# A change to a kernel

A Trainium2 kernel in raw Bass. Each change is traced through the code before it is run; then its result is given, and at the end why.

## The kernel

This version passes the check below. Parts that the changes do not touch are left out, as marked.

~~~python
from contextlib import ExitStack
import concourse.bass as bass
from concourse import mybir
F32 = mybir.dt.float32
F16 = mybir.dt.float16
I32 = mybir.dt.int32
U32 = mybir.dt.uint32
ACT = mybir.ActivationFunctionType
ALU = mybir.AluOpType
AX = mybir.AxisListType.X
P = 128
D = 256
C = D // P
HEADS, HD = 16, 16
MAGIC = 1.5 * 2.0 ** 23
SW = 256.0
# ... lines 17 to 22 left out
        self.sem, self.start = sem, start
def gated_flamingo(nc, a, out, stage=99):
    T = a["x"].shape[0]
    NT = T // P
# ... lines 27 to 31 left out
    EI = a["dn0"].shape[1]
    EG = 2 * EI
    EC = EI // 2
    SI = a["sdn0"].shape[0]
    SG = 2 * SI
    SCH = SG // P
    SFULL = SI // P
# ... lines 39 to 45 stand in the diff
        def sb(name, shape, dt=F32):
            return ctx.enter_context(nc.sbuf_tensor("sb_" + name, shape, dt))
        def sem(name):
            return ctx.enter_context(nc.semaphore(name))
        PS = ctx.enter_context(nc.psum_tensor("PS", [P, 8, 512], F32))
        x_sb = sb("x_sb", [P, NT, D])
        idf = sb("idf", [P, P])
# ... lines 53 to 65 left out
        EXP_COLS = 16 * (2 * C * EG + 2 * 2 * D)
        region = sb("region", [P, EXP_COLS], F16)
        reg32 = region[:, :].bitcast(F32)
        half = EXP_COLS // 2
        GU = (region[:, half:half + 8 * 4 * EG // 1].rearrange("p (e h c n) -> p e h c n", e=8, h=2, c=C),
              region[:, 0:16 * 4 * EG].rearrange("p (e h c n) -> p e h c n", e=16, h=2, c=C))
        DN = (region[0:EC, half + 8 * 4 * EG:EXP_COLS].rearrange("p (e h c n) -> p e h c n", e=8, h=2, c=2),
              region[0:EC, 16 * 4 * EG:EXP_COLS].rearrange("p (e h c n) -> p e h c n", e=16, h=2, c=2))
        sgu = sb("sgu", [P, 2, C, SG], F16)
        sdn = sb("sdn", [P, 2, SFULL + 1, D], F16)
        stg = sb("stg", [P, 4, 2 * EG])
        xnT = sb("xnT", [P, 2, C, T], F16)
# ... lines 78 to 97 left out
        wk1 = sb("wk1", [P, 4, 512])
        wkh = sb("wkh", [P, 8, 512], F16)
        w0_as_f32 = wa0[:, :, :, :].rearrange("p h c n -> p (h c n)").bitcast(F32)
        xg = w0_as_f32.rearrange("p (r d) -> p r d", d=D)
# ... lines 102 to 110 left out
        slotu = sb("slotu", [P, 4, NT], U32)
        wsel = sb("wsel", [P, 4, NT])
        sgate = sb("sgate", [P, NT])
        texp = sb("texp", [1, max(NS)], I32)
        texpf = sb("texpf", [1, max(NS)])
        phase = sem("phase")
# ... lines 117 to 123 left out
        shared_ready = [sem(f"shared_ready{l}") for l in range(2)]
        experts_ready = [sem(f"experts_ready{l}") for l in range(2)]
        shared_used = sem("shared_used"); experts_used = sem("experts_used")
# ... lines 127 to 130 left out
        def steps(eng, total, unroll, lead, tail, fn):
            rounds = (total - lead - tail) // unroll
            for s in range(lead):
                fn(0, s)
            with eng.Fori(0, rounds) as i:
                for s in range(unroll):
                    fn(i * unroll, lead + s)
            for s in range(lead + rounds * unroll, total):
                fn(0, s)
        def at_least(eng, s, base, n):
            if isinstance(base, int) and base + n <= 0:
                return
            assert isinstance(base, int) or n > 0, "a wait on a register's value has to be positive"
            if isinstance(s, Count):
                s, n = s.sem, n + s.start
            if isinstance(base, int):
                if base + n > 0:
                    eng.wait_ge(s, base + n)
            else:
                eng.wait_ge(s, base + n)
        def meet(eng, n):
            eng.drain().then_inc(phase, 1)
            eng.wait_ge(phase, 3 * n)
        w0f, w1f, ctxf = reg32[:, 0:2560], reg32[:, 2560:4608], reg32[:, 4608:5632]
        rwf = [reg32[:, 5632:5632 + C * 9], reg32[:, 5664:5664 + C * 17]]
        def inside(base, s, lo, hi):
            return not isinstance(base, int) or lo <= base + s < hi
# ... lines 158 to 169 left out
        def stats(t):
            xt = x_sb[:, t, :] if isinstance(t, int) else x_sb[:, t, :].rearrange("p o d -> p (o d)")
            m = mv[:, t, :] if isinstance(t, int) else mv[:, t, :].rearrange("p o d -> p (o d)")
            nc.vector.bn_stats(bst[:, :], xt)
            nc.vector.drain()
            nc.vector.bn_aggr(mv1[:, :], bst[:, :])
            nc.vector.drain()
            nc.vector.tensor_copy(m, mv1[:, :])
        def stats_end(n):
            nc.vector.drain()
            nc.vector.tensor_scalar(ve[:, :], mv[:, :, 1], LN_EPS, None, ALU.add).then_inc(stats_ready, 1)
        def mm3(out_, lhs, rhs, more=False, begun=False):
            for c in range(C):
                for n, (i, j) in enumerate(HL):
                    last = nc.tensor.matmul(out_, lhs(i, c), rhs(j, c), start=(c == 0 and n == 0 and not begun),
                                            stop=(c == C - 1 and n == 2 and not more))
            return last
        KSH = SFULL + 1
        BLK = T // 512
        def both(name, *first):
            s = sem(name)
            return Count(s, 0), Count(s, first[0])
# ... lines 192 to 198 left out
        r_exp = both("r_exp", 1)
        r_sel = both("r_sel", 1)
        r_count = both("r_count", 1)
        r_slots = both("r_slots", 1)
        s_gu = both("s_gu", BLK * KSH)
        s_silu = both("s_silu", BLK * KSH)
        s_h = both("s_h", BLK * KSH)
        s_hh = both("s_hh", BLK * KSH)
# ... lines 207 to 227 stand in the diff
            for t in range(NT + 1):
                if t < NT:
                    at_least(pe, r_xn[l], 0, t + 1)
                    if t >= 2:
                        at_least(pe, r_xl[l], 0, t - 1)
                    for c in range(C):
                        last = nc.tensor.transpose(PS[:, t % 2, c * P:(c + 1) * P], xnf[:, t, c * P:(c + 1) * P], idf[:, :])
                    last.then_inc(r_xT[l].sem, 1)
                if t >= 1:
# ... lines 237 to 240 left out
                    mm3(PS[:, 2 + (t - 1) % 2, 0:n], lambda i, c: xnT[:, i, c, (t - 1) * P:t * P],
                        lambda j, c: rw[l][:, j, c, :]).then_inc(r_lg[l].sem, 1)
            at_least(pe, r_sel[l], 0, 1)
            cnt = PS[:, 0, 0:(NT + 1) * E[l]]
            nc.tensor.matmul(cnt, tri[:, :], selm[:, :, 0:E[l]], start=True, stop=False, skip_group_check=True)
            for t in range(NT):
                last = nc.tensor.matmul(PS[:, 0, (t + 1) * E[l]:(NT + 1) * E[l]], ones_h[:, :],
# ... lines 248 to 254 stand in the diff
                nc.scalar.activation(xnT[:, 0, :, t * P:(t + 1) * P],
                                     PS[:, t % 2, 0:D].rearrange("p (c n) -> p c n", c=C), ACT.Copy).then_inc(r_xh[l].sem, 1)
# ... lines 257 to 263 stand in the diff
            for t in range(NT + 2):
                if t < NT:
                    nc.vector.tensor_scalar(xnf[:, t, :], x_sb[:, t, :], mv[:, t, 0:1], rstd[:, t:t + 1],
                                            ALU.subtract, ALU.mult).then_inc(r_xn[l].sem, 1)
                if 1 <= t <= NT:
                    at_least(dve, r_xh[l], 0, t)
                    s = slice((t - 1) * P, t * P)
                    nc.vector.tensor_tensor(xnT[:, 1, :, s], PS[:, (t - 1) % 2, 0:D].rearrange("p (c n) -> p c n", c=C),
                                            xnT[:, 0, :, s], ALU.subtract).then_inc(r_xl[l].sem, 1)
# ... lines 273 to 280 left out
            nc.vector.tensor_tensor(ex[:, :, 0:n], L, bc(sm[:, 0, :], n), ALU.subtract).then_inc(r_shift[l].sem, 1)
# ... lines 282 to 335 left out
            for k in range(k_):
                nc.vector.scalar_tensor_tensor(hot, R, float(k), slotv[:, :, 0:n], ALU.is_equal, ALU.mult)
                dve.drain()
                nc.vector.tensor_reduce(slotk[:, k, :], hot, AX, ALU.add)
                dve.drain()
            nc.vector.tensor_copy(slotu[:, 0:k_, :], slotk[:, 0:k_, :])
            w = wk1[:, :, :].rearrange("p a b -> p (a b)")[0:1, 0:NS[l] * n].rearrange("p (j e) -> p j e", e=n)
            nc.vector.tensor_tensor(w, bc(tileno[:, 0:NS[l]], n), sm[0:1, 5:6, 0:n].broadcast_to([1, NS[l], n]), ALU.is_ge)
            dve.drain()
            nc.vector.tensor_reduce(texpf[:, 0:NS[l]], w, AX, ALU.add)
# ... lines 346 to 367 stand in the diff
            for t in range(NT):
                for k in range(TOPK[l]):
# ... lines 370 to 561 stand in the diff
        q_int = sem("q_int"); q_T = sem("q_T"); q_ready = sem("q_ready")
        h_qk = sem("h_qk"); h_max = sem("h_max"); h_exp = sem("h_exp"); h_int = sem("h_int"); h_pT = sem("h_pT")
        h_pc = sem("h_pc"); h_pv = sem("h_pv")
# ... lines 565 to 622 left out
        def quantise(dve, x_, y_, s_, r_, n, scale=1.0):
# ... lines 624 to 635 left out
        def attn1_keys_dve(dve):
# ... lines 637 to 652 left out
            for t in range(KT):
# ... lines 654 to 664 left out
                kk = wkh[:, 4 + t, :].rearrange("p (h i d) -> p h i d", i=2, d=HD)
                nc.vector.tensor_copy(kk[:, :, 0, :], k3)
                dve.drain()
                nc.vector.tensor_tensor(kk[:, :, 1, :], k3, kk[:, :, 0, :], ALU.subtract).then_inc(p_kq, 1)
        def row_of(base, s, ap):
            if isinstance(base, int):
                return ap[:, base + s]
            v = ap[:, bass.ds(base + s, 1)]
# ... lines 673 to 679 stand in the diff
                for c in range(C):
                    last = nc.tensor.transpose(PS[:, 7, c * P:(c + 1) * P], q_row[:, c * P:(c + 1) * P], idf[:, :])
                last.then_inc(q_xT, 1)
            def query_products(tb, ts):
                at_least(pe, q_xl, tb, ts + 1)
                mm3(PS[:, 7, 0:D], lambda i, c: q_hl[:, i, c * P:(c + 1) * P],
# ... lines 686 to 738 left out
            def step(base, s):
# ... lines 740 to 753 left out
                if inside(base, ts, 1, NT + 1):
# ... lines 755 to 757 left out
                        project(base, ts - 1)
            queries(0, 0)
            query_products(0, 0)
# ... lines 761 to 767 stand in the diff
            n = (NT - 3) // 2
            with eng.Fori(0, n) as i:
                for s in range(2 * PAIRS, 4 * PAIRS):
                    step(i * 2, s)
            for s in range(2 * PAIRS, (NT - 2 * n + 1) * PAIRS + 1):
# ... lines 773 to 779 stand in the diff
                nc.scalar.activation(q_hl[:, 0, :], PS[:, 7, 0:D], ACT.Copy).then_inc(q_xh, 1)
            def query_copies(tb, ts):
                at_least(act, q_T, tb, ts + 1)
                nc.scalar.activation(q_iT[ts % 2].rearrange("p g n -> p (g n)"), PS[:, 7, :].bitcast(F16)[:, 0:2 * D],
                                     ACT.Copy).then_inc(q_ready, 1)
            def exponentials(base, s):
# ... lines 786 to 789 left out
                for h in range(2):
                    head = 2 * pair + h
                    last = nc.scalar.activation(h_e[u][:, h, :], PS[:, 2 * u + h, :], ACT.Exp, bias=h_nb[u][:, h:h + 1],
                                                scale=q_s[v][:, head:head + 1], accum_out=o_sum[v][:, head:head + 1])
                last.then_inc(h_exp, 1)
            def copies(base, s):
# ... lines 796 to 798 left out
                nc.scalar.activation(h_T[u].rearrange("p a b -> p (a b)"), PS[:, 4 + u, :].bitcast(F16),
                                     ACT.Copy).then_inc(h_pc, 1)
            def output_high(tb, ts):
                at_least(act, o_T, tb, ts + 1)
                at_least(act, o_y, tb, ts)
                for c in range(C):
                    last = nc.scalar.activation(o_hl[:, 0, c * P:(c + 1) * P], PS[:, 7, c * P:(c + 1) * P], ACT.Copy,
                                                scale=sv[:, c:c + 1])
                last.then_inc(o_hi, 1)
            def step(base, s):
# ... lines 809 to 813 left out
                if inside(base, ts, 0, NT - 1):
# ... lines 815 to 817 left out
                        query_copies(base, ts + 1)
                if inside(base, ts, 1, NT + 1) and pair == 6:
                    output_high(base, ts - 1)
# ... lines 821 to 830 stand in the diff
                nc.vector.tensor_scalar(q_row, row_of(tb, ts, x_sb), row_of(tb, ts, mv)[:, 0:1],
                                        row_of(tb, ts, rstd)[:, 0:1] if not isinstance(tb, int) else rstd[:, tb + ts:tb + ts + 1],
                                        ALU.subtract, ALU.mult).then_inc(q_xn, 1)
            def queries_low(tb, ts):
                at_least(dve, q_xh, tb, ts + 1)
                at_least(dve, q_ps, tb, ts)
                nc.vector.tensor_tensor(q_hl[:, 1, :], PS[:, 7, 0:D], q_hl[:, 0, :], ALU.subtract).then_inc(q_xl, 1)
            def query_integers(tb, ts):
# ... lines 839 to 846 left out
                nc.vector.tensor_scalar(q_i.rearrange("p (h i d) -> p h i d", i=2, d=HD),
                                        q_t.rearrange("p (h d) -> p h d", d=HD).unsqueeze(2).broadcast_to([P, HEADS, 2, HD]),
                                        MAGIC, -MAGIC, ALU.add, ALU.add).then_inc(q_int, 1)
# ... lines 850 to 860 left out
            def integers(base, s):
# ... lines 862 to 864 left out
                nc.vector.tensor_scalar(h_p[u], h_e[u], MAGIC, -MAGIC, ALU.add, ALU.add).then_inc(h_int, 1)
# ... lines 866 to 882 left out
            def update(tb, ts):
                at_least(dve, o_y, tb, ts + 1)
                xt = row_of(tb, ts, x_sb)
                nc.vector.scalar_tensor_tensor(xt, PS[:, 7, 0:D], tgw[:, 1:2], xt, ALU.mult, ALU.add)
                dve.drain()
                nc.vector.tensor_tensor(xt, xt, bp[:, :], ALU.add).then_inc(o_x, 1)
# ... lines 889 to 913 left out
                        query_integers(base, ts + 1)
            queries(0, 0)
            queries_low(0, 0)
# ... lines 917 to 923 stand in the diff
                         a["ctxT"].rearrange("(c p) n -> p c n", c=C)).then_inc(ld_ctx, 16)
            sp.dma_start(w0f.rearrange("p (c n) -> p c n", c=C),
                         a["wa0"].rearrange("(c p) n -> p c n", c=C)).then_inc(ld_w0, 16)
            sp.dma_start(x_sb[:, :, :], a["x"].rearrange("(t p) d -> p t d", p=P)).then_inc(ld_x, 16)
            sp.dma_start(g4[:, 0:2], a["g_xattn"].rearrange("(o n) -> o n", o=1).broadcast_to([P, 2])).then_inc(ld_small, 16)
            sp.dma_start(g4[:, 2:4], a["g_ffn"].rearrange("(o n) -> o n", o=1).broadcast_to([P, 2])).then_inc(ld_small, 16)
            for dst, name in ((bq, "bq"), (bk, "bk"), (bp, "bp")):
                sp.dma_start(dst[:, :], a[name].rearrange("(o n) -> o n", o=1).broadcast_to([P, D])).then_inc(ld_small, 16)
            sp.dma_start(bv[:, :], a["bvT"]).then_inc(ld_small, 16)
            sp.dma_start(bg[:, :], a["bgT"]).then_inc(ld_small, 16)
# ... lines 934 to 938 left out
            if stage >= 3:
                sp.wait_ge(const_ready, 1)
                for l in range(2):
                    v = xs[l].rearrange("(p r) d -> p r d", p=P)
                    sp.dma_start(v, zero[:, :].unsqueeze(1).broadcast_to([P, NS[l], D])).then_inc(zeroed[l], 16)
# ... lines 944 to 947 left out
            def load_layer(l, r0):
# ... lines 949 to 956 left out
                def two_experts(base, s):
                    for k in range(2):
                        e = base * 2 + 2 * s + k if isinstance(base, int) else bass.ds(base * 2 + (2 * s + k), 1)
                        ge = a[f"gu{l}"][e] if isinstance(base, int) else a[f"gu{l}"][e, :, :].rearrange("o h n -> (o h) n")
                        de = a[f"dn{l}"][e] if isinstance(base, int) else a[f"dn{l}"][e, :, :].rearrange("o h n -> (o h) n")
                        load(2 * k, (base, r0 + 2 + s), ge.rearrange("(c p) n -> p c n", c=C), 2 * EG)
                        load(2 * k + 1, (base, r0 + 2 + s), de.rearrange("(c p) n -> p c n", c=2), 2 * D, EC)
                steps(sp, E[l] // 2, 1, 0, 0, two_experts)
            if stage >= 3:
                load_layer(0, 0)
                ffn_dma(sp, 0)
            if stage >= 6:
# ... lines 969 to 979 stand in the diff
            pl.wait_ge(stg_loaded[slot], seen)
            w = stg[0:rows, slot, 0:cols]
            s = swb[0:rows, 0:1].broadcast_to([rows, cols])
            nc.gpsimd.tensor_tensor(hi, w, s, ALU.mult)
            nc.gpsimd.tensor_tensor(w, w, s, ALU.mult)
            pl.drain()
            return nc.gpsimd.tensor_tensor(lo, w, hi, ALU.subtract).then_inc(stg_split[slot], 1)
        def split_layer(pl, l, r0):
            if l == 1:
                pl.wait_ge(shared_used, 1)
# ... lines 990 to 997 left out
            pl.drain().then_inc(shared_ready[l], 1)
            if l == 1:
                pl.wait_ge(experts_used, 1)
# ... lines 1001 to 1006 left out
            pl.drain().then_inc(experts_ready[l], 1)
        @block.gpsimd
        def _(pl):
# ... lines 1010 to 1018 left out
            pl.drain()
# ... lines 1020 to 1029 left out
            pl.drain()
# ... lines 1031 to 1033 left out
            pl.drain().then_inc(const_ready, 1)
            for n in range(1 if stage < 2 else 2 if stage < 4 else 3 if stage < 5 else 4):
# ... lines 1036 to 1041 left out
                pl.wait_ge(stats_ready, n + 1)
# ... lines 1043 to 1048 left out
        def _(act):
            act.wait_ge(ld_ctx, 16)
            nc.scalar.activation(ctxT[:, 0].rearrange("p c n -> p (c n)"), ctxf, ACT.Copy).then_inc(hi_done, 1)
            act.wait_ge(ld_w0, 16)
            nc.scalar.activation(wa0[:, 0].rearrange("p c n -> p (c n)"), w0f, ACT.Copy, scale=SW).then_inc(hi_done, 1)
            act.wait_ge(ld_w1, 16)
            nc.scalar.activation(wa1[:, 0].rearrange("p c n -> p (c n)"), w1f, ACT.Copy, scale=SW).then_inc(hi_done, 1)
            act.wait_ge(ld_rw, 32)
            for l in range(2):
                nc.scalar.activation(rw[l][:, 0].rearrange("p c n -> p (c n)"), rwf[l], ACT.Copy, scale=SW).then_inc(hi_done, 1)
            act.wait_ge(ld_small, 112)
            nc.scalar.activation(tg[:, :], g4[:, :], ACT.Tanh).then_inc(tg_ready, 1)
            for t in range(KT):
# ... lines 1062 to 1067 left out
                nc.scalar.activation(wkh[:, 2 * u, 0:D], PS[:, u, D:2 * D], ACT.Copy, scale=1 / SW).then_inc(kv_parts, 1)
                act.wait_ge(kv_k, t + 1)
                nc.scalar.activation(wkh[:, 2 * u + 1, 0:D], wk1[:, 2 * u + 1, 0:D], ACT.Copy).then_inc(kv_kh, 1)
                for b in (2 * t, 2 * t + 1):
                    act.wait_ge(sum_f, b + 1)
                    nc.scalar.activation(KV[:, 0, b].rearrange("p m k e -> p (m k e)"), la_t[b % 2],
                                         ACT.Copy).then_inc(sum_hi, 1)
            meet(act, 1)
            if stage >= 1:
                def batch(base, s):
                    u = s % 2
                    if inside(base, s, 0, NB):
                        at_least(act, a_xT, base, s + 1)
                        nc.scalar.activation(la_xh, PS[:, 0, :], ACT.Copy).then_inc(a_xh, 1)
# ... lines 1082 to 1092 left out
                        nc.scalar.activation(la_ph, la_phi, ACT.Copy).then_inc(a_phih, 1)
                    if inside(base, s, 1, NB + 1):
# ... lines 1095 to 1099 left out
                        nc.scalar.activation(la_oh, la_og, ACT.Copy).then_inc(a_ogh, 1)
# ... lines 1101 to 1113 left out
        def _(dve):
            nc.vector.memset(z_eps[:, :], Z_EPS)
            dve.wait_ge(hi_done, 1)
            nc.vector.tensor_tensor(ctxT[:, 1].rearrange("p c n -> p (c n)"), ctxf,
                                    ctxT[:, 0].rearrange("p c n -> p (c n)"), ALU.subtract).then_inc(lo_done, 1)
# ... lines 1119 to 1130 left out
            for t in range(KT):
                u = t % 2
                dve.wait_ge(kv_parts, t + 1)
                nc.vector.scalar_tensor_tensor(wk1[:, 2 * u + 1, 0:D], wk1[:, 2 * u, 0:D], 1.0, wk1[:, 2 * u, D:2 * D],
                                               ALU.min, ALU.add).then_inc(kv_k, 1)
# ... lines 1136 to 1154 left out
            if stage >= 1:
                dve.wait_ge(rstd_ready, 1)
                def normalise(base, s):
                    at_least(dve, a_xT, base, s - 1)
                    for i in range(2):
                        row = 2 * (s % 2) + i
                        if isinstance(base, int):
                            t = 2 * (base + s) + i
                            xt, m, r = x_sb[:, t, :], mv[:, t, 0:1], rstd[:, t:t + 1]
                        else:
                            t = bass.ds(base * 2 + (2 * s + i), 1)
                            xt, m, r = x_sb[:, t, :].rearrange("p o d -> p (o d)"), mv[:, t, 0], rstd[:, t]
                        last = nc.vector.tensor_scalar(xnf[:, row, :], xt, m, r, ALU.subtract, ALU.mult)
                    last.then_inc(a_xn, 1)
                def batch(base, s):
# ... lines 1170 to 1181 left out
                    if inside(base, s, 1, NB + 1):
# ... lines 1183 to 1195 left out
                        for i in range(2):
                            t = 2 * b + i if b is not None else bass.ds(base * 2 + (2 * (s - 1) + i), 1)
                            xt = x_sb[:, t, :] if b is not None else x_sb[:, t, :].rearrange("p o d -> p (o d)")
# ... lines 1199 to 1348 left out
~~~

## The check

Each version is built for the chip and then run in the instruction-level simulator with its race detector on. The run must end, and the outputs must be finite and agree with the reference within bounds. A version can fail by a data race, a semaphore race, a deadlock, NaN or inf, wrong values, a read of memory that it has not written, or a refusal by the build. The simulator fills memory that was never written with NaN and refuses most reads of bytes that still belong to an earlier tile. The race detector takes semaphore waits and drains, with what follows from them, as order. Queue order serves between TensorE's matmuls and transposes, except in the row-tile case below; on another engine it does not order a compute instruction's write after an earlier compute instruction's read, whatever the distance. It also counts as data races, when nothing orders them, two engines on one PSUM bank and 32-partition quadrant, reads included; two matmuls from different row tiles of one tiling mode into one bank and quadrant; and two Pool instructions in which different Q7 cores both read or both write the same 16 partitions, the cores being counted from each operand's start partition. A wait on an engine's compute instruction covers its earlier compute instructions. Most reads of SBUF or PSUM bytes last written under another tensor's name are refused, padding included.

## Change 1, to the kernel above

~~~diff
--- before.py
+++ after.py
@@ -39,7 +39,8 @@
     SREM = SI - SFULL * P
     E = (a["gu0"].shape[0], a["gu1"].shape[0])
     TOPK = (2, 4)
-    NS = tuple((T * TOPK[l] + E[l] * (P - 1)) // P for l in range(2))
+    NG = tuple(((T * TOPK[l] + E[l] * (P - 1)) // P + 1) // 2 for l in range(2))
+    NS = tuple(2 * n for n in NG)
     xs = [nc.dram_tensor(f"expert_in_{l}", [NS[l] * P, D], F32, kind="Internal").ap() for l in range(2)]
     ys = [nc.dram_tensor(f"expert_out_{l}", [NS[l] * P, D], F32, kind="Internal").ap() for l in range(2)]
     with ExitStack() as ctx:
@@ -207,21 +208,22 @@
         s_hl = both("s_hl", BLK * KSH)
         s_d = both("s_d", BLK * KSH)
         s_accr = both("s_accr", BLK)
-        e_xT = both("e_xT", NS[0])
-        e_xh = both("e_xh", NS[0])
-        e_xl = both("e_xl", NS[0])
-        e_gu = both("e_gu", NS[0])
-        e_silu = both("e_silu", NS[0])
-        e_h = both("e_h", NS[0])
-        e_hT = both("e_hT", NS[0])
-        e_hh = both("e_hh", NS[0])
-        e_hl = both("e_hl", NS[0])
-        e_d = both("e_d", NS[0])
-        e_y = both("e_y", NS[0])
-        e_ld = list(zip(*(both(f"e_ld{u}", 16 * ((NS[0] + 1 - u) // 2)) for u in range(2))))
-        e_st = list(zip(*(both(f"e_st{u}", 16 * ((NS[0] + 1 - u) // 2)) for u in range(2))))
-        c_ld = list(zip(*(both(f"c_ld{r}", 16 * len(range(r, NT * TOPK[0], 6))) for r in range(6))))
-        c_used = both("c_used", NT * TOPK[0])
+        e_xT = both("e_xT", NG[0])
+        e_xh = both("e_xh", NG[0])
+        e_xl = both("e_xl", NG[0])
+        e_gu = both("e_gu", NG[0])
+        e_silu = both("e_silu", NG[0])
+        e_h = both("e_h", NG[0])
+        e_hT = both("e_hT", NG[0])
+        e_hh = both("e_hh", NG[0])
+        e_hl = both("e_hl", NG[0])
+        e_d = both("e_d", NG[0])
+        e_y = both("e_y", NG[0])
+        e_ld = list(zip(*(both(f"e_ld{u}", 16 * (NG[0] // 2)) for u in range(2))))
+        e_st = list(zip(*(both(f"e_st{u}", 16 * (NG[0] // 2)) for u in range(2))))
+        RING = (4, 2)
+        c_ld = list(zip(*(both(f"c_ld{r}", 16 * TOPK[0] * NT // RING[0]) for r in range(RING[0]))))
+        c_used = both("c_used", NT)
         scattered = both("scattered", 16 * NT * TOPK[0])
         def route_pe(pe, l):
             n = E[l] + 1
@@ -248,7 +250,7 @@
                                         selm[:, t:t + 1, 0:E[l]].broadcast_to([P, NT - t, E[l]]),
                                         start=False, stop=(t == NT - 1), skip_group_check=True)
             last.then_inc(r_count[l].sem, 1)
-            meet(pe, 3 + 5 * l)
+            meet(pe, 3 + 4 * l)
         def route_act(act, l):
             for t in range(NT):
                 at_least(act, r_xT[l], 0, t + 1)
@@ -257,7 +259,7 @@
             at_least(act, r_shift[l], 0, 1)
             nc.scalar.activation(ex[:, :, 0:E[l]], ex[:, :, 0:E[l]], ACT.Exp)
             nc.scalar.activation(sm[:, 1, :], lg[:, :, E[l]], ACT.Exp, scale=-1.0).then_inc(r_exp[l].sem, 1)
-            meet(act, 3 + 5 * l)
+            meet(act, 3 + 4 * l)
         def route_dve(dve, l):
             n, k_ = E[l], TOPK[l]
             dve.wait_ge(rstd_ready, 2 + 2 * l)
@@ -346,22 +348,23 @@
             dve.drain()
             nc.vector.tensor_scalar(texp[:, 0:NS[l]], texpf[:, 0:NS[l]], float(n - 1), None, ALU.min)
             dve.drain().then_inc(r_slots[l].sem, 1)
-            meet(dve, 3 + 5 * l)
-        def tile_rows(ap, base, s):
-            v = ap.rearrange("(t p) d -> t p d", p=P)
+            meet(dve, 3 + 4 * l)
+        def group_rows(ap, base, s):
+            v = ap.rearrange("(g n p) d -> g p n d", p=P, n=2)
             return v[base + s] if isinstance(base, int) else \
-                v[bass.ds(base + s, 1), :, :].rearrange("o p d -> (o p) d")
+                v[bass.ds(base + s, 1), :, :, :].rearrange("o p n d -> (o p) n d")
         def ffn_dma(sp, l):
             at_least(sp, scattered[l], 0, 16 * NT * TOPK[l])
-            def slot_tile(base, s):
+            def group(base, s):
                 u = s % 2
-                if inside(base, s, 0, NS[l]):
+                if inside(base, s, 0, NG[l]):
                     at_least(sp, e_xT[l], base, s - 1)
-                    sp.dma_start(xg[:, u, :], tile_rows(xs[l], base, s)).then_inc(e_ld[l][u].sem, 16)
-                if inside(base, s, 2, NS[l] + 2):
+                    sp.dma_start(xg[:, 2 * u:2 * u + 2, :], group_rows(xs[l], base, s)).then_inc(e_ld[l][u].sem, 16)
+                if inside(base, s, 2, NG[l] + 2):
                     at_least(sp, e_y[l], base, s - 1)
-                    sp.dma_start(tile_rows(ys[l], base, s - 2), xg[:, 2 + u, :]).then_inc(e_st[l][u].sem, 16)
-            steps(sp, NS[l] + 2, 2, 2, 2, slot_tile)
+                    sp.dma_start(group_rows(ys[l], base, s - 2), xg[:, 4 + 2 * u:6 + 2 * u, :])\
+                        .then_inc(e_st[l][u].sem, 16)
+            steps(sp, NG[l] + 2, 2, 2, 2, group)
         def ffn_pool(pl, l):
             at_least(pl, r_slots[l], 0, 1)
             pl.wait_ge(zeroed[l], 16)
@@ -370,192 +373,189 @@
                     nc.gpsimd.indirect_dma_start(xs[l][:, :], bass.IndirectOffsetOnAxis(ap=slotu[:, k, t:t + 1], axis=0),
                                                  xnf[:, t, :], None).then_inc(scattered[l].sem, 16)
             for u in range(2):
-                at_least(pl, e_st[l][u], 0, 16 * ((NS[l] + 1 - u) // 2))
-            for n in range(NT * TOPK[l]):
-                t, k, r = n // TOPK[l], n % TOPK[l], n % 6
-                if n >= 6:
-                    at_least(pl, c_used[l], 0, n - 5)
-                nc.gpsimd.indirect_dma_start(xg[:, 4 + r, :], None, ys[l][:, :],
-                                             bass.IndirectOffsetOnAxis(ap=slotu[:, k, t:t + 1], axis=0))\
-                    .then_inc(c_ld[l][r].sem, 16)
+                at_least(pl, e_st[l][u], 0, 16 * (NG[l] // 2))
+            for t in range(NT):
+                r = t % RING[l]
+                at_least(pl, c_used[l], 0, t + 1 - RING[l])
+                for k in range(TOPK[l]):
+                    nc.gpsimd.indirect_dma_start(xg[:, r * TOPK[l] + k, :], None, ys[l][:, :],
+                                                 bass.IndirectOffsetOnAxis(ap=slotu[:, k, t:t + 1], axis=0))\
+                        .then_inc(c_ld[l][r].sem, 16)
+        HALF = BLK // 2 * KSH
+        def halves(half, fn):
+            for s in range(half * HALF, (half + 1) * HALF + 1):
+                fn(s, s < (half + 1) * HALF, s > half * HALF)
         def ffn_pe(pe, l):
-            pe.wait_ge(shared_ready[l], 1)
-            def shared_step(base, s):
+            def shared_step(s, front, back):
                 u, k, b = s % 2, s % KSH, s // KSH
-                q6 = base * KSH
-                if inside(base, b, 0, BLK):
-                    at_least(pe, s_h[l], q6, s - 1)
-                    lo_ = (base + b) * 512 if isinstance(base, int) else None
-                    rhs = (lambda j, c: xnT[:, j, c, lo_:lo_ + 512]) if lo_ is not None else \
-                        (lambda j, c: xnT[:, j, c, bass.ds(base * 512 + b * 512, 512)])
+                if front:
+                    at_least(pe, s_h[l], 0, s - 1)
                     for h in range(2 if k < SFULL else 1):
-                        last = mm3(PS[:, 2 * u + h, :], lambda i, c: sgu[:, i, c, (2 * k + h) * P:(2 * k + h + 1) * P], rhs)
+                        last = mm3(PS[:, 2 * u + h, :], lambda i, c: sgu[:, i, c, (2 * k + h) * P:(2 * k + h + 1) * P],
+                                   lambda j, c: xnT[:, j, c, b * 512:(b + 1) * 512])
                     last.then_inc(s_gu[l].sem, 1)
-                if inside(base, s, 1, 10 ** 6):
+                if back:
                     kd, v = (s - 1) % KSH, (s - 1) % 2
                     r = P if kd < SFULL else SREM
-                    at_least(pe, s_hh[l], q6, s)
-                    at_least(pe, s_hl[l], q6, s)
+                    at_least(pe, s_hh[l], 0, s)
+                    at_least(pe, s_hl[l], 0, s)
                     if kd == 0:
-                        at_least(pe, s_accr[l], base, (s - 1) // KSH)
+                        at_least(pe, s_accr[l], 0, (s - 1) // KSH)
                     for i in range(4):
                         for n, (h, j) in enumerate(HL):
                             last = nc.tensor.matmul(PS[:, 4 + i, 0:D], wkh[0:r, 2 * h + v, i * P:(i + 1) * P],
                                                     sdn[0:r, j, kd, :], start=(kd == 0 and n == 0),
                                                     stop=(kd == KSH - 1 and n == 2))
                     last.then_inc(s_d[l].sem, 1)
-            blocks(pe, shared_step)
-            pe.drain().then_inc(shared_used, 1)
-            meet(pe, 4 + 5 * l)
+            pe.wait_ge(shared_ready[l], 1)
+            halves(0, shared_step)
             pe.wait_ge(experts_ready[l], 1)
             at_least(pe, r_slots[l], 0, 1)
+            at_least(pe, s_accr[l], 0, BLK // 2)
             def transposes(base, s):
                 at_least(pe, e_ld[l][s % 2], base * 8, 16 * (s // 2 + 1))
-                at_least(pe, e_xl[l], base, s - 1)
-                for c in range(C):
-                    last = nc.tensor.transpose(PS[:, s % 2, c * P:(c + 1) * P], xg[:, s % 2, c * P:(c + 1) * P], idf[:, :])
+                for n in range(2):
+                    for c in range(C):
+                        last = nc.tensor.transpose(PS[:, 4 + s % 2, (2 * n + c) * P:(2 * n + c + 1) * P],
+                                                   xg[:, 2 * (s % 2) + n, c * P:(c + 1) * P], idf[:, :])
                 last.then_inc(e_xT[l].sem, 1)
-            def expert(base, s):
-                j = slice(base + s, base + s + 1) if isinstance(base, int) else bass.ds(base + s, 1)
-                return pe.value_load(texp[0:1, j], min_val=0, max_val=E[l] - 1)
-            def slot_tile(base, s):
+            def experts(base, s):
+                j = slice(2 * (base + s), 2 * (base + s) + 2) if isinstance(base, int) else bass.ds(base * 2 + 2 * s, 2)
+                return nc.values_load_multi_w_load_instructions(
+                    texp[0:1, j], [mybir.EngineType.PE], min_val=0, max_val=E[l] - 1,
+                    skip_runtime_bounds_check_because="the table's entries are clamped to E - 1 where it is written")[1]
+            def group(base, s):
                 u = s % 2
-                if inside(base, s, 0, NS[l]):
-                    e = expert(base, s)
-                    at_least(pe, e_xh[l], base, s + 1)
+                if inside(base, s, 0, NG[l] - 1):
+                    transposes(base, s + 1)
+                if inside(base, s, 0, NG[l]):
+                    e = experts(base, s)
                     at_least(pe, e_xl[l], base, s + 1)
-                    at_least(pe, e_h[l], base, s - 1)
-                    mm3(PS[:, 2 + u, 0:EG], lambda i, c: wkh[:, u, i * D + c * P:i * D + (c + 1) * P],
-                        lambda h, c: GU[l][:, bass.ds(e, 1), h, c, :].rearrange("p o n -> p (o n)")).then_inc(e_gu[l].sem, 1)
-                    if inside(base, s, 0, NS[l] - 1):
-                        transposes(base, s + 1)
-                if inside(base, s, 1, NS[l] + 1):
-                    v = (s - 1) % 2
-                    e = expert(base, s - 1)
-                    at_least(pe, e_hh[l], base, s)
-                    at_least(pe, e_hl[l], base, s)
-                    at_least(pe, e_y[l], base, s - 2)
-                    mm3(PS[:, 6 + v, 0:D], lambda i, c: wkh[0:EC, 2 + v, i * D + c * P:i * D + (c + 1) * P],
-                        lambda h, c: DN[l][:, bass.ds(e, 1), h, c, :].rearrange("p o n -> p (o n)")).then_inc(e_d[l].sem, 1)
-                if inside(base, s, 0, NS[l]):
-                    at_least(pe, e_h[l], base, s + 1)
-                    at_least(pe, e_hl[l], base, s - 1)
-                    for c in range(C):
-                        last = nc.tensor.transpose(PS[0:EC, 4 + u, c * P:(c + 1) * P],
-                                                   wk1[:, 2 + u, c * EC:(c + 1) * EC], idf[:, :])
+                    for n in range(2):
+                        last = mm3(PS[:, 2 * u + n, 0:EG], lambda i, c: wkh[:, 2 * u + i, (2 * n + c) * P:(2 * n + c + 1) * P],
+                                   lambda h, c: GU[l][:, bass.ds(e[n], 1), h, c, :].rearrange("p o n -> p (o n)"))
+                    last.then_inc(e_gu[l].sem, 1)
+                at_least(pe, e_y[l], base, s - 2)
+                if inside(base, s, 1, NG[l] + 1):
+                    at_least(pe, e_h[l], base, s)
+                    for n in range(2):
+                        for c in range(C):
+                            last = nc.tensor.transpose(PS[0:EC, 6, (2 * n + c) * P:(2 * n + c + 1) * P],
+                                                       wk1[:, 3 - u, n * EI + c * EC:n * EI + (c + 1) * EC], idf[:, :])
                     last.then_inc(e_hT[l].sem, 1)
+                if inside(base, s, 2, NG[l] + 2):
+                    e = experts(base, s - 2)
+                    for n in range(2):
+                        last = mm3(PS[:, 7, n * D:(n + 1) * D],
+                                   lambda i, c: wkh[0:EC, 4 + 2 * u + i, (2 * n + c) * P:(2 * n + c + 1) * P],
+                                   lambda h, c: DN[l][:, bass.ds(e[n], 1), h, c, :].rearrange("p o n -> p (o n)"))
+                    last.then_inc(e_d[l].sem, 1)
             transposes(0, 0)
-            steps(pe, NS[l] + 1, 2, 3, 2, slot_tile)
+            steps(pe, NG[l] + 2, 2, 4, 3, group)
             pe.drain().then_inc(experts_used, 1)
-            meet(pe, 5 + 5 * l)
-        def blocks(eng, fn):
-            fn(0, 0)
-            fn(0, 1)
-            with eng.Fori(0, BLK - 1) as i:
-                for s in range(2, KSH + 2):
-                    fn(i, s)
-            for s in range(2, KSH + 1):
-                fn(BLK - 1, s)
+            at_least(pe, e_y[l], 0, NG[l])
+            halves(1, shared_step)
+            pe.drain().then_inc(shared_used, 1)
+            meet(pe, 4 + 4 * l)
         def ffn_act(act, l):
-            def shared_step(base, s):
-                u, k, b = s % 2, s % KSH, s // KSH
-                q6 = base * KSH
-                if inside(base, b, 0, BLK):
+            def shared_step(s, front, back):
+                if front:
+                    u, k = s % 2, s % KSH
                     r = P if k < SFULL else SREM
-                    at_least(act, s_gu[l], q6, s + 1)
-                    at_least(act, s_h[l], q6, s - 1)
+                    at_least(act, s_gu[l], 0, s + 1)
+                    at_least(act, s_h[l], 0, s - 1)
                     nc.scalar.activation(wk1[0:r, u, :], PS[0:r, 2 * u, :], ACT.Silu, scale=1 / SW).then_inc(s_silu[l].sem, 1)
-                    at_least(act, s_h[l], q6, s + 1)
-                    at_least(act, s_d[l], q6, s - 1)
+                    at_least(act, s_h[l], 0, s + 1)
+                    at_least(act, s_d[l], 0, s - 1)
                     nc.scalar.activation(wkh[0:r, u, :], wk1[0:r, 2 + u, :], ACT.Copy).then_inc(s_hh[l].sem, 1)
-            blocks(act, shared_step)
-            meet(act, 4 + 5 * l)
+            halves(0, shared_step)
             def high_x(base, s):
                 at_least(act, e_xT[l], base, s + 1)
-                at_least(act, e_gu[l], base, s - 1)
-                nc.scalar.activation(wkh[:, s % 2, 0:D], PS[:, s % 2, 0:D], ACT.Copy).then_inc(e_xh[l].sem, 1)
-            def slot_tile(base, s):
+                nc.scalar.activation(wkh[:, 2 * (s % 2), :], PS[:, 4 + s % 2, :], ACT.Copy).then_inc(e_xh[l].sem, 1)
+            def group(base, s):
                 u = s % 2
-                at_least(act, e_gu[l], base, s + 1)
-                at_least(act, e_h[l], base, s - 1)
-                nc.scalar.activation(wk1[:, u, 0:EI], PS[:, 2 + u, 0:EI], ACT.Silu, scale=1 / SW).then_inc(e_silu[l].sem, 1)
-                if inside(base, s, 0, NS[l] - 1):
+                if inside(base, s, 0, NG[l] - 1):
                     high_x(base, s + 1)
-                at_least(act, e_hT[l], base, s + 1)
-                at_least(act, e_d[l], base, s - 1)
-                nc.scalar.activation(wkh[0:EC, 2 + u, 0:D], PS[0:EC, 4 + u, 0:D], ACT.Copy).then_inc(e_hh[l].sem, 1)
+                if inside(base, s, 0, NG[l]):
+                    at_least(act, e_gu[l], base, s + 1)
+                    at_least(act, e_h[l], base, s - 1)
+                    nc.scalar.activation(wk1[:, u, 0:EG].rearrange("p (n i) -> p n i", n=2), PS[:, 2 * u:2 * u + 2, 0:EI],
+                                         ACT.Silu, scale=1 / SW).then_inc(e_silu[l].sem, 1)
+                if inside(base, s, 1, NG[l] + 1):
+                    at_least(act, e_hT[l], base, s)
+                    nc.scalar.activation(wkh[0:EC, 6 - 2 * u, :], PS[0:EC, 6, :], ACT.Copy).then_inc(e_hh[l].sem, 1)
             high_x(0, 0)
-            steps(act, NS[l], 2, 2, 1, slot_tile)
-            meet(act, 5 + 5 * l)
+            steps(act, NG[l] + 1, 2, 4, 2, group)
+            halves(1, shared_step)
+            meet(act, 4 + 4 * l)
         def ffn_dve(dve, l):
-            def shared_out(base, b):
-                at_least(dve, s_d[l], base * KSH, (b + 1) * KSH)
+            def shared_out(b):
+                at_least(dve, s_d[l], 0, (b + 1) * KSH)
                 for i in range(4):
-                    if isinstance(base, int):
-                        t = 4 * (base + b) + i
-                        xt, g = x_sb[:, t, :], sgate[:, t:t + 1]
-                    else:
-                        t = bass.ds(base * 4 + (4 * b + i), 1)
-                        xt, g = x_sb[:, t, :].rearrange("p o d -> p (o d)"), sgate[:, t]
-                    last = nc.vector.scalar_tensor_tensor(xt, PS[:, 4 + i, 0:D], g, xt, ALU.mult, ALU.add)
+                    t = 4 * b + i
+                    last = nc.vector.scalar_tensor_tensor(x_sb[:, t, :], PS[:, 4 + i, 0:D], sgate[:, t:t + 1], x_sb[:, t, :],
+                                                          ALU.mult, ALU.add)
                 last.then_inc(s_accr[l].sem, 1)
-            def shared_step(base, s):
+            def combine(t):
+                r = t % RING[l]
+                at_least(dve, c_ld[l][r], 0, 16 * TOPK[l] * (t // RING[l] + 1))
+                for k in range(TOPK[l]):
+                    dve.drain()
+                    last = nc.vector.scalar_tensor_tensor(x_sb[:, t, :], xg[:, r * TOPK[l] + k, :], wsel[:, k, t:t + 1],
+                                                          x_sb[:, t, :], ALU.mult, ALU.add)
+                last.then_inc(c_used[l].sem, 1)
+                if l == 0:
+                    dve.drain()
+                    stats(t)
+            def shared_step(s, front, back):
                 u, k, b = s % 2, s % KSH, s // KSH
-                q6 = base * KSH
-                if k == 1 and inside(base, b, 1, 10 ** 6) and s > KSH:
-                    shared_out(base, b - 1)
-                if inside(base, b, 0, BLK):
+                if front:
                     r = P if k < SFULL else SREM
-                    at_least(dve, s_silu[l], q6, s + 1)
-                    at_least(dve, s_hh[l], q6, s - 1)
+                    at_least(dve, s_silu[l], 0, s + 1)
+                    at_least(dve, s_hh[l], 0, s - 1)
                     up = PS[0:r, 2 * u + 1, :] if k < SFULL else PS[SREM:2 * SREM, 2 * u, :]
                     nc.vector.scalar_tensor_tensor(wk1[0:r, 2 + u, :], up, 1 / SW, wk1[0:r, u, :],
                                                    ALU.mult, ALU.mult).then_inc(s_h[l].sem, 1)
-                    at_least(dve, s_hh[l], q6, s + 1)
-                    at_least(dve, s_d[l], q6, s - 1)
+                    at_least(dve, s_hh[l], 0, s + 1)
+                    at_least(dve, s_d[l], 0, s - 1)
                     nc.vector.tensor_tensor(wkh[0:r, 2 + u, :], wk1[0:r, 2 + u, :], wkh[0:r, u, :],
                                             ALU.subtract).then_inc(s_hl[l].sem, 1)
-            blocks(dve, shared_step)
-            shared_out(BLK - 1, 0)
-            meet(dve, 4 + 5 * l)
+                if back and k == 0:
+                    shared_out(b - 1)
+                if front and s >= HALF + 1:
+                    combine(s - HALF - 1)
+            halves(0, shared_step)
             def low_x(base, s):
                 at_least(dve, e_xh[l], base, s + 1)
-                at_least(dve, e_gu[l], base, s - 1)
-                nc.vector.tensor_tensor(wkh[:, s % 2, D:2 * D], PS[:, s % 2, 0:D], wkh[:, s % 2, 0:D],
+                nc.vector.tensor_tensor(wkh[:, 2 * (s % 2) + 1, :], PS[:, 4 + s % 2, :], wkh[:, 2 * (s % 2), :],
                                         ALU.subtract).then_inc(e_xl[l].sem, 1)
-            def slot_tile(base, s):
+            def group(base, s):
                 u = s % 2
-                if inside(base, s, 0, NS[l]):
+                if inside(base, s, 0, NG[l] - 1):
+                    low_x(base, s + 1)
+                if inside(base, s, 0, NG[l]):
                     at_least(dve, e_silu[l], base, s + 1)
-                    at_least(dve, e_hT[l], base, s - 1)
-                    nc.vector.scalar_tensor_tensor(wk1[:, 2 + u, 0:EI], PS[:, 2 + u, EI:EG], 1 / SW, wk1[:, u, 0:EI],
+                    nc.vector.scalar_tensor_tensor(wk1[:, 2 + u, 0:EG].rearrange("p (n i) -> p n i", n=2),
+                                                   PS[:, 2 * u:2 * u + 2, EI:EG], 1 / SW,
+                                                   wk1[:, u, 0:EG].rearrange("p (n i) -> p n i", n=2),
                                                    ALU.mult, ALU.mult).then_inc(e_h[l].sem, 1)
-                    if inside(base, s, 0, NS[l] - 1):
-                        low_x(base, s + 1)
-                if inside(base, s, 1, NS[l] + 1):
-                    v = (s - 1) % 2
-                    at_least(dve, e_d[l], base, s)
-                    at_least(dve, e_st[l][v], base * 8, 16 * ((s - 1) // 2))
-                    nc.vector.tensor_copy(xg[:, 2 + v, :], PS[:, 6 + v, 0:D]).then_inc(e_y[l].sem, 1)
-                if inside(base, s, 0, NS[l]):
-                    at_least(dve, e_hh[l], base, s + 1)
+                if inside(base, s, 1, NG[l] + 1):
+                    at_least(dve, e_hh[l], base, s)
+                    nc.vector.tensor_tensor(wkh[0:EC, 7 - 2 * u, :], PS[0:EC, 6, :], wkh[0:EC, 6 - 2 * u, :],
+                                            ALU.subtract).then_inc(e_hl[l].sem, 1)
+                if inside(base, s, 2, NG[l] + 2):
                     at_least(dve, e_d[l], base, s - 1)
-                    nc.vector.tensor_tensor(wkh[0:EC, 2 + u, D:2 * D], PS[0:EC, 4 + u, 0:D], wkh[0:EC, 2 + u, 0:D],
-                                            ALU.subtract).then_inc(e_hl[l].sem, 1)
+                    at_least(dve, e_st[l][u], base * 8, 16 * ((s - 2) // 2))
+                    nc.vector.tensor_copy(xg[:, 4 + 2 * u:6 + 2 * u, :].rearrange("p n d -> p (n d)"), PS[:, 7, :])\
+                        .then_inc(e_y[l].sem, 1)
             low_x(0, 0)
-            steps(dve, NS[l] + 1, 2, 3, 2, slot_tile)
-            for n in range(NT * TOPK[l]):
-                t, k, r = n // TOPK[l], n % TOPK[l], n % 6
-                at_least(dve, c_ld[l][r], 0, 16 * (n // 6 + 1))
-                dve.drain()
-                nc.vector.scalar_tensor_tensor(x_sb[:, t, :], xg[:, 4 + r, :], wsel[:, k, t:t + 1], x_sb[:, t, :],
-                                               ALU.mult, ALU.add).then_inc(c_used[l].sem, 1)
-                if k == TOPK[l] - 1 and l == 0:
-                    dve.drain()
-                    stats(t)
+            steps(dve, NG[l] + 2, 2, 4, 3, group)
+            halves(1, shared_step)
+            for t in range(HALF - 1, NT):
+                combine(t)
             if l == 0:
                 stats_end(2)
-            meet(dve, 5 + 5 * l)
+            meet(dve, 4 + 4 * l)
         p_v = sem("p_v"); p_vq = sem("p_vq"); p_vT = sem("p_vT"); p_vd = sem("p_vd"); p_k = sem("p_k")
         p_kq = sem("p_kq"); p_kT = sem("p_kT"); p_kd = sem("p_kd"); p_zero = sem("p_zero")
         q_xn = sem("q_xn"); q_xT = sem("q_xT"); q_xh = sem("q_xh"); q_xl = sem("q_xl"); q_ps = sem("q_ps")
@@ -673,7 +673,7 @@
             return v if len(ap.shape) == 2 else v.rearrange("p o d -> p (o d)")
         def attn1_pe(pe):
             attn1_keys_pe(pe)
-            meet(pe, 6)
+            meet(pe, 5)
             def queries(tb, ts):
                 at_least(pe, q_xn, tb, ts + 1)
                 at_least(pe, o_x, tb, ts - 2)
@@ -761,7 +761,7 @@
             query_transposes(0, 0)
             logits(0, 0)
             tiles(pe, step)
-            meet(pe, 7)
+            meet(pe, 6)
         def tiles(eng, step):
             for s in range(2 * PAIRS):
                 step(0, s)
@@ -773,7 +773,7 @@
                 step(2 * n, s)
         def attn1_act(act):
             attn1_keys_act(act)
-            meet(act, 6)
+            meet(act, 5)
             def queries(tb, ts):
                 at_least(act, q_xT, tb, ts + 1)
                 at_least(act, q_ps, tb, ts)
@@ -821,10 +821,10 @@
             queries(0, 0)
             query_copies(0, 0)
             tiles(act, step)
-            meet(act, 7)
+            meet(act, 6)
         def attn1_dve(dve):
             attn1_keys_dve(dve)
-            meet(dve, 6)
+            meet(dve, 5)
             dve.wait_ge(rstd_ready, 3)
             def queries(tb, ts):
                 at_least(dve, q_xT, tb, ts)
@@ -917,7 +917,7 @@
             query_integers(0, 0)
             tiles(dve, step)
             stats_end(3)
-            meet(dve, 7)
+            meet(dve, 6)
         @block.sync
         def _(sp):
             sp.dma_start(ctxf.rearrange("p (c n) -> p c n", c=C),
@@ -969,11 +969,11 @@
                 load_layer(1, 2 + E[0] // 2)
                 ffn_dma(sp, 1)
                 for t in range(NT):
-                    at_least(sp, c_used[1], 0, TOPK[1] * (t + 1))
+                    at_least(sp, c_used[1], 0, t + 1)
                     sp.dma_start(out.rearrange("(t p) d -> t p d", p=P)[t], x_sb[:, t, :]).then_inc(out_done, 16)
                 sp.wait_ge(out_done, 16 * NT)
             else:
-                sp.wait_ge(phase, 3 * {0: 1, 1: 2, 2: 3, 3: 5, 4: 7, 5: 8}[stage])
+                sp.wait_ge(phase, 3 * {0: 1, 1: 2, 2: 3, 3: 4, 4: 6, 5: 7}[stage])
                 sp.dma_start(out.rearrange("(t p) d -> p t d", p=P), x_sb[:, :, :]).then_inc(out_done, 16)
                 sp.wait_ge(out_done, 16)
         def split_on_pool(pl, slot, seen, cols, hi, lo, rows=P):
~~~

### Trace

1. The diff, hunk by hunk.
 - Sizes: `NG` is half of the rounded-up slot count, and `NS = 2 * NG`.
 - Semaphores: the `e_*` bases count groups, `e_ld`/`e_st` take `16 * (NG[0] // 2)`, `RING = (4, 2)`, `c_ld` has 4 semaphores, and `c_used` counts tiles.
 - Meets: one fewer per layer (`4 + 4 * l`, then 5, 6), and the stage table follows.
 - `ffn_dma`: one DMA per two slot tiles; xg rows 0..3 are loads, rows 4..7 are results.
 - `ffn_pool`: gathers into `r * TOPK + k`.
 - `ffn_pe`/`ffn_act`/`ffn_dve`: first shared half, experts in groups, second shared half with `combine` interleaved. Banks for experts: 0..3 gate/up, 4/5 x transposes, 6 h transposes, 7 down product.
 - `wkh` slots 0..3 hold x high/low, 4..7 hold h high/low. The output loop waits `c_used[1]` at `t + 1`.

2. Sizes. The printed `rwf` widths `C * 9` and `C * 17` point to E = (8, 16). T is not printed. With T = 2048 as an example, NS was (39, 79) and becomes (40, 80), with NG = (20, 40). Both are even, so `16 * (NG // 2)` is exact for both parities. xg: `RING * TOPK` = 8 rows for each layer. `w0_as_f32` has 2560 columns, which makes 10 rows of 256. It fits.

3. Meets. Are three engines still counted alike? Per layer: route 3, ffn 4; attention 5 and 6; layer 1 route 7, ffn 8. Each of PE, ACT and DVE uses the same numbers, so the phase values 3n are reached once each.

4. Shared halves, taking KSH = 6 and BLK = 4 (HALF = 12). `halves(0)` runs s = 0..12; s = 12 has only `back`, so PE gives `s_d` = 12, and DVE at k = 0 runs `shared_out(1)`. `halves(1)` runs s = 12..24; s = 12 has only `front`. At s = 13 PE waits `s_accr` >= 2, already reached. `combine` covers t = 0..10 at s = 13..23, then 11..15 afterwards. `shared_out(2)` at s = 18 precedes `combine(8)` at s = 21. The tile order is right.

5. Could Pool block the combines? `split_layer(pl, 1)` waits for `shared_used`, which now comes after the second half. It also waits for `experts_used`, which in the passing kernel already needed the scatters of `ffn_pool(0)`. The call lines are left out, but that wait forces the split to follow `ffn_pool(0)`. No cycle there.

6. `c_ld`: two or four gathers share one semaphore. The wait is `16 * TOPK * (t // RING + 1)`, the whole sum, and the next gathers on that r wait for `c_used` >= t + 1 - RING. An early partial count cannot satisfy it.

7. Entry to the experts on PE. `at_least(pe, s_accr[l], 0, BLK // 2)` covers DVE's reads of banks 4..7. `high_x(0)` waits `e_xT` >= 1, after all PE shared products, so wkh slot 0 is free.

8. x high/low reuse. `high_x(s + 1)` waits `e_xT` >= s + 2; that transpose follows gate product s - 1 in PE's order, and TensorE matmuls complete in program order per the Trainium skill's TensorE page. The removed `e_gu` waits are replaced by this.

9. SP trips of `group` in `ffn_dma`, layer 0.
 - s = 0: load group 0 into rows 0..1, `e_ld[0]` = 16.
 - s = 1: `at_least(..., s - 1)` with 0 returns; load group 1, `e_ld[1]` = 16.
 - s = 2 (first in the Fori, base register 0): waits `e_xT` >= 1, loads group 2, `e_ld[0]` = 32. Then `at_least(sp, e_y[l], base, s - 1)` waits `e_y` >= 1 before the store of group 0.
 - s = 3: only past that wait, `e_xT` >= 2, loads group 3, `e_ld[1]` = 32.

10. PE trips of `group`.
 - `transposes(0, 0)`: `e_ld[0]` >= 16, met.
 - s = 0: `transposes(0, 1)` needs `e_ld[1]` >= 16, met; gate product 0.
 - s = 1: `transposes(0, 2)` needs `e_ld[0]` >= 32, met by SP's s = 2 load, issued before its `e_y` wait. Gate product 1, `e_h` >= 1, then h transposes of group 0.
 - s = 2: `transposes(base, s + 1)` comes first and needs `e_ld[1]` >= 16 * (3 // 2 + 1) = 32, the load of group 3.

11. Does anything supply `e_y` = 1 while PE waits there? The only increment is DVE's `tensor_copy(xg[:, 4 + 2 * u:...])` under `inside(base, s, 2, NG[l] + 2)`, after `at_least(dve, e_d[l], base, s - 1)`, so it needs `e_d` >= 1 at s = 2. `e_d` is incremented only in PE's fourth block, `inside(base, s, 2, NG[l] + 2)`, first at s = 2, after `transposes(0, 3)`. So PE s = 2 waits for load 3, load 3 stands behind SP's `e_y` >= 1, `e_y` waits for `e_d`, and `e_d` waits for PE s = 2. The cycle is closed.

12. Was the cycle absent before? The old down product of tile s - 1 was issued in PE's step s, so `e_y` >= 1 followed PE's step 1, and load 3 was not needed until step 2. The new schedule delays the down product by one group, while SP keeps load s behind the store of s - 3. No counter is pre-filled: these Counts start at 0 for layer 0, and no other printed line increments `e_ld[1]`.

13. Another place: PE's wait `e_y` >= s - 2 vanishes at s = 2, where bank 6 and `wkh` of group 0 have no direct `e_hl` wait. For s >= 3, `e_y` of group s - 3 follows DVE's low part of group s - 2, which orders both. At s = 2 the deadlock comes ahead of these accesses, so the gap is never reached.

14. Operands: `group_rows` merges a size-one `o`, as the existing `DN[...]` view does. The silu reads two banks at once, which the Trainium skill's advanced-details page allows. The signature and register use of `values_load_multi_w_load_instructions` are not visible and carry no finding.

15. Weighing: the cycle at the first layer's third group holds on every schedule, needs no data value and depends only on NG >= 4. It is met before the s = 2 accesses of step 13. The forecast is a hang among PE, SP and DVE, with ACT waiting behind them.

Verdict before the run: it deadlocks (chance of passing: 3 in 100).

### Result

The version deadlocked.

~~~text
DeadlockException: Deadlock detected!
simulate(): machine quiescent with 22 timeline(s) still parked — deadlock:
  core 0 I-11088: parked on SemWait { wait: SyncWait { sync_type: semaphore, id: 183, ant_name: Some("e_y"), wait_mode: sem_ge_reg, wait_value: None, wait_reg: Some("SP_tmp_127") }, receive_overhead_ns: 0 }
  core 0 I-1526: parked on SemWait { wait: SyncWait { sync_type: semaphore, id: 173, ant_name: Some("e_xT"), wait_mode: sem_ge_imm, wait_value: Some(4), wait_reg: None }, receive_overhead_ns: 8 }
  core 0 I-3188: parked on SemWait { wait: SyncWait { sync_type: semaphore, id: 174, ant_name: Some("e_xh"), wait_mode: sem_ge_imm, wait_value: Some(4), wait_reg: None }, receive_overhead_ns: 7 }
[cut]
~~~

## Trying a fix

Steps 9 to 11 found it: SP's register wait on `e_y` keeps load 3 back, leaving `e_xT` and `e_xh` below 4. PE's entry is cut. Storing group s - 3 releases that load; an `e_hl` wait closes step 13's bank 6 gap, which deadlock hid.

~~~diff
--- before.py
+++ after.py
@@ -361,9 +361,9 @@
                     at_least(sp, e_xT[l], base, s - 1)
                     sp.dma_start(xg[:, 2 * u:2 * u + 2, :], group_rows(xs[l], base, s)).then_inc(e_ld[l][u].sem, 16)
-                if inside(base, s, 2, NG[l] + 2):
-                    at_least(sp, e_y[l], base, s - 1)
-                    sp.dma_start(group_rows(ys[l], base, s - 2), xg[:, 4 + 2 * u:6 + 2 * u, :])\
-                        .then_inc(e_st[l][u].sem, 16)
-            steps(sp, NG[l] + 2, 2, 2, 2, group)
+                if inside(base, s, 3, NG[l] + 3):
+                    at_least(sp, e_y[l], base, s - 2)
+                    sp.dma_start(group_rows(ys[l], base, s - 3), xg[:, 6 - 2 * u:8 - 2 * u, :])\
+                        .then_inc(e_st[l][1 - u].sem, 16)
+            steps(sp, NG[l] + 3, 2, 3, 3, group)
         def ffn_pool(pl, l):
             at_least(pl, r_slots[l], 0, 1)
@@ -437,4 +437,5 @@
                     last.then_inc(e_gu[l].sem, 1)
                 at_least(pe, e_y[l], base, s - 2)
+                at_least(pe, e_hl[l], base, s - 1)
                 if inside(base, s, 1, NG[l] + 1):
                     at_least(pe, e_h[l], base, s)
~~~

Load s + 1 now stands behind `e_y` >= s - 2, which PE's step s - 1 supplies before step s needs the load. Rows and `e_st` keep the parity of the stored group, and lead 3 with tail 3 keeps the loop in range. The `e_hl` wait is met by DVE's step s - 1 and covers both readers of bank 6. The remaining risk lies in parts the deadlock hid: the second shared half, the combines and left-out lines. Chance of passing: 84 in 100.

The patched version passed the check.

The run confirms both hunks together; neither ran alone, so the pass does not prove the `e_hl` hunk, and no chip ran the version. The patch cures the ring and keeps the grouped experts. Each result store but the last three now follows one more load. From s = 3 the `e_hl` wait repeats order that `e_y` gave, so the `e_y` wait could move below the h transposes, next to the bank 7 product; that version was not run.

## Why change 1 failed

The deciding rule comes from the code: SP issues in one stream with blocking waits, so a load that is needed to produce the first result must not stand behind the wait for that result. Before the change the down product of tile 0 came in PE step 1, before load 3 was needed. The hang page of the Trainium skill names unsatisfiable waits as a cause of hangs, so a chip would hang too (not run).

The trace in hindsight. The forecast was right, and for the real cause. Steps 9 to 11 decided it and hold. Step 15 is wrong to put ACT only behind the cycle: at s = 2 DVE runs `low_x(0, 3)` first and parks on `e_xh` >= 4, which ACT's `high_x(0, 3)` must supply after `e_xT` >= 4, so ACT stands between DVE and PE in the ring that the messages show. Recounted: NG 20 and 40 for the assumed T, waits 16, 32 and 32, `combine` 0..10 then 11..15.

Step 13's second fault is real in the code, but no run showed it alone: at s = 2, `e_y` >= 0 is no wait, and the `e_h` >= 2 increment precedes DVE's first `e_hl`. The patched version does not have it; it waits `e_hl` >= `s - 1`.

Step 5 leans on left-out call lines, and steps 2 and 4 on assumed sizes. The patched version's pass settles step 14's builder doubt, since that call is unchanged.

To carry over. When a software pipeline gains a stage, list for each in-order queue which later load stands behind a wait on a result, and check that the result does not itself need that load. Also check that each wait reused for another buffer is already positive in the first trip in which that buffer needs it.
